# A change to a kernel

A Trainium2 kernel in Tile for eight cores. Each change is traced through the code before it is run; then its result is given, and at the end why.

## The inputs

From the reference program:

~~~python
kernel_name = 'mk_macaron_d1_jaxref_r4_77af8a'
~~~

The reference program's inputs, by name, type and shape, before any split over the cores:

~~~text
L0_attn_hidden_states: bfloat16 [8, 512, 256]
L0_attn_Wq: bfloat16 [256, 256]
L0_attn_bq: bfloat16 [256]
L0_attn_Wk: bfloat16 [256, 256]
L0_attn_bk: bfloat16 [256]
L0_attn_Wv: bfloat16 [256, 256]
L0_attn_bv: bfloat16 [256]
L0_attn_Wo: bfloat16 [256, 256]
L0_attn_bo: bfloat16 [256]
L0_attn_pos_bias: bfloat16 [16, 128, 128]
L0_ffn_macro_w: bfloat16 [256, 4]
L0_ffn_micro_w: bfloat16 [4, 256, 2]
L0_ffn_gate_w: bfloat16 [8, 256, 512]
L0_ffn_up_w: bfloat16 [8, 256, 512]
L0_ffn_down_w: bfloat16 [8, 512, 256]
~~~

## The kernel

This version passes the check below. Parts that the changes do not touch are left out, as marked.

~~~python
import concourse.bass as bass
import concourse.tile as tile
from concourse import mybir
BF = mybir.dt.bfloat16
F16 = mybir.dt.float16
F32 = mybir.dt.float32
I32 = mybir.dt.int32
ALU = mybir.AluOpType
ACT = mybir.ActivationFunctionType
AX = mybir.AxisListType.X
C1, C2 = 96, 104
CM = 104
def input_shard_spec():
    return {"L0_attn_hidden_states": (("core_a", "core_b", "hbm"), None, None)}
def kernel(tc, ins, outs):
    nc = tc.nc
    V, S, G, T = nc.vector, nc.scalar, nc.gpsimd, nc.tensor
# ... lines 18 to 24 left out
    ):
        def pair():
            return pp.tile([128, 2, 512], F32, name="pair", bufs=2)
        def bank():
            return pp.tile([128, 512], F32, name="bank", bufs=2)
        def accb():
            return pp.tile([128, 512], F32, name="accb", bufs=2)
        xb = [cp.tile([128, 2, 256], BF, name=f"xb{h}") for h in range(2)]
        xr = x_in.rearrange("(t p) d -> p t d", p=128)
        nc.sync.dma_start(out=xb[0][:], in_=xr[:, 0:2, :])
        wma = cp.tile([128, 2, 4], BF, name="wma")
        nc.scalar.dma_start(out=wma[:], in_=W["ffn_macro_w"].rearrange("(k p) g -> p k g", p=128))
        wmi = cp.tile([128, 8, 2], BF, name="wmi")
        nc.scalar.dma_start(out=wmi[:], in_=W["ffn_micro_w"].rearrange("g (k p) e -> p (g k) e", p=128))
        wmi_k = wmi[:].rearrange("p (g k) e -> p k g e", k=2)
        nc.sync.dma_start(out=xb[1][:], in_=xr[:, 2:4, :])
        gw = [[cp.tile([128, 2, 512], BF, name=f"gw{g}{e}") for e in range(2)] for g in range(4)]
        uw = [[cp.tile([128, 2, 512], BF, name=f"uw{g}{e}") for e in range(2)] for g in range(4)]
        dw = [[cp.tile([128, 4, 256], BF, name=f"dw{g}{e}") for e in range(2)] for g in range(4)]
        for g in range(4):
            for e in range(2):
                nc.sync.dma_start(out=gw[g][e][:], in_=W["ffn_gate_w"][2 * g + e].rearrange("(k p) f -> p k f", p=128))
                nc.sync.dma_start(out=uw[g][e][:], in_=W["ffn_up_w"][2 * g + e].rearrange("(k p) f -> p k f", p=128))
                nc.sync.dma_start(out=dw[g][e][:], in_=W["ffn_down_w"][2 * g + e].rearrange("(k p) d -> p k d", p=128))
        wq = cp.tile([128, 2, 256], BF, name="wq")
        wk = cp.tile([128, 2, 256], BF, name="wk")
        wv = cp.tile([128, 2, 256], BF, name="wv")
        wo = cp.tile([128, 2, 256], BF, name="wo")
        for t, n in ((wq, "attn_Wq"), (wk, "attn_Wk"), (wv, "attn_Wv"), (wo, "attn_Wo")):
            nc.sync.dma_start(out=t[:], in_=W[n].rearrange("(k p) d -> p k d", p=128))
        bvec_b = cp.tile([128, 3, 2], BF, name="bvec_b")
        for i, n in enumerate(("attn_bq", "attn_bk", "attn_bv")):
            nc.sync.dma_start(out=bvec_b[:, i, :], in_=W[n].rearrange("(k p) -> p k", p=128))
        bo_b = cp.tile([128, 256], BF, name="bo_b")
        nc.sync.dma_start(out=bo_b[:], in_=W["attn_bo"][None, :].broadcast_to([128, 256]))
        bias_b = cp.tile([128, 16, 128], BF, name="bias_b")
# ... lines 61 to 67 stand in the diff
        mode = {"now": False}
        class Res:
            def __init__(self, kind):
                self.kind, self.frees, self.tile = kind, 0, None
        class Op:
            pass
        def op(eng, dur, fn, deps=(), alloc=(), free=(), after=()):
            o = Op()
            o.cand = [(e, d) for e, d in zip(eng, dur)] if isinstance(eng, (list, tuple)) else [(eng, dur)]
            o.fn, o.deps, o.after = fn, [d for d in deps if d is not None], list(after)
            o.alloc = [alloc] if isinstance(alloc, Res) else list(alloc)
            o.free = [free] if isinstance(free, Res) else list(free)
            for r in o.free:
                r.frees += 1
            o.end = None
            o.idx = len(ops)
            if mode["now"]:
                if fn:
                    o.eng, o.end = o.cand[0][0], 0.0
                    fn(ENG[o.eng])
                return o
            ops.append(o)
            return o
        def arrival(t):
            o = op("D", 0.0, None)
            o.end, o.eng = t, "D"
            return o
        def run_order():
            avail = {k: [0.0] * n for k, n in slots.items()}
            free_at = {"PE": 1.0, "V": 1.0, "S": 1.0, "G": 1.0}
            todo = [o for o in ops if o.end is None]
            order = []
            users = {}
            for o in ops:
                for d in o.deps:
                    users.setdefault(d.idx, []).append(o)
            for o in reversed(ops):
                o.tail = max([u.tail for u in users.get(o.idx, [])], default=0.0) + min(d for _, d in o.cand) + 0.15
            for o in ops:
                o.rank = -o.tail if RANK else o.idx
            while todo:
                best = None
                for o in todo:
                    if any(d.end is None for d in o.deps) or any(d.end is None for d in o.after):
# ... lines 112 to 115 left out
                    for d in o.deps:
# ... lines 117 to 124 left out
                if best is None:
                    print({k: [r.kind + str(o.idx) for o in order for r in o.alloc if r.frees and r.kind == k] for k in slots})
                    print([(o.idx, [r.kind for r in o.alloc]) for o in todo if all(d.end is not None for d in o.deps)])
                    print([(o.idx, [a.idx for a in o.after if a.end is None]) for o in todo if any(d.end is None for d in o.after)])
                assert best is not None, "no operation can be placed"
                _, o, e, s, d = best
# ... lines 131 to 135 left out
                for r in o.free:
# ... lines 137 to 154 left out
        def copy(e, out, in_):
            if e is S:
                S.copy(out, in_)
# ... lines 158 to 161 left out
        S.activation(out=warm[:], in_=warm[:], func=ACT.Silu)
        onesb = cp.tile([128, 128], BF, name="onesb")
# ... lines 164 to 166 left out
        identb = cp.tile([128, 128], BF, name="identb")
        G.affine_select(out=identb[:], in_=onesb[:], pattern=[[1, 128]], compare_op=ALU.is_equal, fill=0.0, base=0, channel_multiplier=-1)
        pw_i = cp.tile([128, 4], I32, name="pw_i")
        G.iota(pw_i[:], [[-1, 4]], base=4, channel_multiplier=0)
        tri16 = cp.tile([128, 128], F16, name="tri16")
        G.affine_select(out=tri16[:], in_=onesb[:], pattern=[[1, 128]], compare_op=ALU.is_gt, fill=0.0, base=0, channel_multiplier=-1)
        pw = cp.tile([128, 4], F32, name="pw")
        G.tensor_copy(pw[:], pw_i[:])
        iota_i = cp.tile([128, 4 * CM], I32, name="iota_i")
        G.iota(iota_i[:], [[1, 4 * CM]], base=0, channel_multiplier=0)
        base = {}
        for C in (C1, C2):
            b_i = cp.tile([1, 8], I32, name=f"b_i{C}")
# ... lines 180 to 188 left out
        par_i = cp.tile([128, 2], I32, name="par_i")
        G.iota(par_i[:], [[16, 2]], base=16, channel_multiplier=1)
        V.tensor_scalar(out=par_i[:], in0=par_i[:], scalar1=4, scalar2=1, op0=ALU.logical_shift_right, op1=ALU.bitwise_and)
# ... lines 192 to 198 left out
        G.memset(rcnt[64:128, 6:7], 1.0)
        vw = [cp.tile([128, 16, 17], F16, name=f"vw{w}") for w in range(7)]
        for w in range(7):
            G.memset(vw[w][:, :, 16:17], 1.0)
        ncs = cp.tile([128, 12], F32, name="ncs")
        aX = [arrival(2.6), arrival(4.0)]
        aR = arrival(3.9)
        aG, aU, aD = {}, {}, {}
        tt = 4.6
        for g in range(4):
            for e in range(2):
                for dst in (aG, aU, aD):
                    tt += 0.794
                    dst[g, e] = arrival(tt)
        aW = arrival(tt + 2.0)
        aB = arrival(tt + 5.2)
        names = iter(range(100000))
        def new(shape, dt, n):
            return cp.tile(shape, dt, name=f"{n}_{next(names)}")
        def router_mm(out, xT_k, k, start, stop):
            T.matmul(out[:, 0:4], lhsT=xT_k, rhs=wma[:, k, :], start=start, stop=stop, skip_group_check=True)
            T.matmul(out[:, 4:12].rearrange("p (g e) -> p g e", e=2), lhsT=xT_k, rhs=wmi_k[:, k], start=False, stop=stop, skip_group_check=True)
        rcs = Res("bank")
        def f_cs(_):
            b = bank(rcs)
            for k in range(2):
                T.matmul(b[:, 0:4], lhsT=onesb[:], rhs=wma[:, k, :], start=(k == 0), stop=(k == 1), skip_group_check=True)
            for k in range(2):
                T.matmul(b[:, 4:12].rearrange("p (g e) -> p g e", e=2), lhsT=onesb[:], rhs=wmi_k[:, k], start=(k == 0), stop=(k == 1), skip_group_check=True)
        o_cs = op("PE", 0.11, f_cs, [aR], alloc=rcs)
        o_ncs = op("V", 0.08, lambda e: V.tensor_scalar(out=ncs[:], in0=rcs.tile[:, 0:12], scalar1=-1.0, scalar2=None, op0=ALU.mult), [o_cs], free=rcs)
        def stats(xt, mv, t, deps):
# ... lines 231 to 248 stand in the diff
            for t in range(2):
                def f(e, t=t):
                    e.tensor_scalar(out=out16[:, t, :], in0=xt[:, t, :], scalar1=mv[:, t, 0:1], scalar2=rstd[:, t:t + 1], op0=ALU.subtract, op1=ALU.mult)
                res.append(op(eng, [{"V": 0.26, "G": 0.6}[x] for x in eng], f, deps))
            return res
        def logits_b16(xt, lg, mv, dx, dst):
            r1, r2 = Res("bank"), Res("bank")
            def f(e):
                tv = bank(r1)[:].bitcast(BF)
                for t in range(2):
                    for k in range(2):
                        T.transpose(tv[:, (2 * t + k) * 128:(2 * t + k + 1) * 128], xt[:, t, k * 128:(k + 1) * 128], identb[:])
            o = op("PE", 0.43, f, [dx], alloc=r1)
            xT = new([128, 4, 128], BF, "xT")
            o = op("S", 0.48, lambda e: S.copy(xT[:].rearrange("p a b -> p (a b)"), r1.tile[:].bitcast(BF)[:, 0:512]), [o], free=r1)
            def f2(e):
                r_ps = bank(r2)
                for t in range(2):
                    for k in range(2):
                        router_mm(r_ps[:, t * 12:(t + 1) * 12], xT[:, 2 * t + k, :], k, t == 0 and k == 0, k == 1)
            o = op("PE", 0.22, f2, [o, aR], alloc=r2)
            def f3(e):
                for t in range(2):
                    V.scalar_tensor_tensor(out=lg[:, t, :], in0=ncs[:], scalar=mv[:, t, 0:1], in1=r2.tile[:, t * 12:(t + 1) * 12], op0=ALU.mult, op1=ALU.add)
            return op("V", 0.29, f3, [o, o_ncs] + dst, free=r2)
        def logits_f32(xt, t, lg, mv, dx, dst):
            r1, r2 = Res("bank"), Res("bank")
            def f(e):
                b = bank(r1)
                for k in range(2):
                    T.transpose(b[:, k * 128:(k + 1) * 128], xt[:, t, k * 128:(k + 1) * 128], ident32[:])
            o = op("PE", 0.6, f, [dx], alloc=r1)
            hi = new([128, 2, 128], F16, "hi")
            lo = new([128, 2, 128], F16, "lo")
            oh = op("S", 0.3, lambda e: S.copy(hi[:].rearrange("p a b -> p (a b)"), r1.tile[:, 0:256]), [o], free=r1)
            ol = op("V", 0.33, lambda e: V.tensor_tensor(out=lo[:].rearrange("p a b -> p (a b)"), in0=r1.tile[:, 0:256], in1=hi[:].rearrange("p a b -> p (a b)"), op=ALU.subtract), [oh], free=r1)
# ... lines 285 to 290 left out
            return op("V", 0.15, lambda e: V.scalar_tensor_tensor(out=lg[:, t, :], in0=ncs[:], scalar=mv[:, t, 0:1], in1=r2.tile[:, 0:12], op0=ALU.mult, op1=ALU.add), [o] + dst, free=r2)
# ... lines 292 to 298 left out
        def route(xt, lg, mv, C, dlg, dst, xeng):
# ... lines 300 to 305 left out
            mx, gm, slot, wm = (new([128, 2, 1], F32, n) for n in ("mx", "gm", "slot", "wm"))
            ge = new([128, 2, 4], F32, "ge")
            oh = new([128, 2, 4], F16, "oh")
            junk = new([128, 2, 4], F32, "junk")
            xn = new([128, 2, 256], F16, "xn")
            P = new([128, 2, NS], F16, "P")
            xg = st.xg = new([128, 2, NS], F16, "xg")
            o_mx = op("V", 0.08, lambda e: V.tensor_reduce(out=mx[:], in_=lg[:, :, 0:4], axis=AX, op=ALU.max), dlg)
            def f(e):
                for t in range(2):
                    V.scalar_tensor_tensor(out=ge[:, t, :], in0=lg[:, t, 0:4], scalar=mx[:, t, :], in1=pw[:], op0=ALU.is_ge, op1=ALU.mult)
            o = op("V", 0.27, f, [o_mx])
            o = op("V", 0.08, lambda e: V.tensor_reduce(out=gm[:], in_=ge[:], axis=AX, op=ALU.max), [o])
            o_oh = op("V", 0.08, lambda e: V.tensor_tensor(out=oh[:], in0=ge[:], in1=gm[:].broadcast_to([128, 2, 4]), op=ALU.is_equal), [o])
# ... lines 320 to 328 left out
            def f(e):
                for t in range(2):
                    V.scalar_tensor_tensor(out=junk[:, t, :], in0=r.tile[:, 4 * t:4 * t + 4], scalar=1.0, in1=oh[:, t, :], op0=ALU.mult, op1=ALU.mult, accum_out=slot[:, t, :])
            o_sl = op("V", 0.16, f, [o], free=r)
            st.o_cm = op("V", 0.08, lambda e: V.tensor_reduce(out=cmax[:, st.n:st.n + 1], in_=r.tile[:, 8:12], axis=AX, op=ALU.max), [o], free=r)
            rstd, o_r = rsqrt(mv, dst)
            o_xn = normalise(xn, xt, mv, rstd, [o_r], xeng)
            o_P = []
            for t in range(2):
                o_P.append(op("V", 0.23, lambda e, t=t: V.tensor_scalar(out=P[:, t, :], in0=iota16[:, 0:NS], scalar1=slot[:, t, :], scalar2=None, op0=ALU.is_equal), [o_sl]))
            st.o_xg = []
            for k in range(2):
                rg = Res("bank")
                def f(e, k=k, rg=rg):
                    b = bank(rg)
                    for t in range(2):
                        T.matmul(b[:, 0:NS], lhsT=xn[:, t, k * 128:(k + 1) * 128], rhs=P[:, t, :], start=(t == 0), stop=(t == 1))
                o = op("PE", mmt(2, NS), f, o_xn + o_P, alloc=rg)
                st.o_xg.append(op(["V", "S"], [0.46, 0.38], lambda e, k=k, rg=rg: copy(e, xg[:, k, :], rg.tile[:, 0:NS]), [o], free=rg))
            rp = Res("bank")
            def f(e):
                pv = bank(rp)[:].bitcast(F16)
                for g in range(4):
                    for t in range(2):
                        T.transpose(pv[0:C, g * 256 + t * 128:g * 256 + (t + 1) * 128], P[:, t, g * C:(g + 1) * C], ident16[:])
            o = op("PE", 0.6, f, o_P, alloc=rp)
            Pt = st.Pt = new([128, 4, 256], F16, "Pt")
            st.o_Pt = op(["S", "V"], [0.9, 1.1], lambda e: copy(e, Pt[0:C].rearrange("p a b -> p (a b)"), rp.tile[:].bitcast(F16)[0:C, 0:1024]), [o], free=rp)
            s3 = new([128, 2, 3], F32, "s3")
            m4 = new([128, 2, 2, 4], F32, "m4")
            sg = new([128, 2, 3], F32, "sg")
            den = new([128, 2, 2], F32, "den")
            we = new([128, 2, 2], F16, "we")
            w1 = op("G", 0.13, lambda e: G.tensor_copy(s3[:, :, 0:1], mx[:]), [o_mx])
            def f(e):
                for t in range(2):
                    G.tensor_tensor(out=m4[:, t], in0=lg[:, t, 4:12].rearrange("p (g e) -> p e g", e=2), in1=oh[:, t, :].unsqueeze(1).broadcast_to([128, 2, 4]), op=ALU.mult)
            w2 = op("G", 0.32, f, [o_oh])
            w2 = op("V", 0.085, lambda e: V.tensor_reduce(out=s3[:, :, 1:3], in_=m4[:], axis=AX, op=ALU.add), [w2])
            w2 = op("G", 0.15, lambda e: G.tensor_tensor(out=s3[:], in0=s3[:], in1=rstd[:].unsqueeze(2).broadcast_to([128, 2, 3]), op=ALU.mult), [w1, w2, o_r])
            w2 = op("S", 0.1, lambda e: S.activation(out=sg[:], in_=s3[:], func=ACT.Tanh, scale=0.5), [w2])
            w2 = op("G", 0.16, lambda e: G.tensor_scalar(out=sg[:], in0=sg[:], scalar1=0.5, scalar2=0.5, op0=ALU.mult, op1=ALU.add), [w2])
            def f(e):
                G.tensor_scalar(out=den[:, :, 0:1], in0=sg[:, :, 0:1], scalar1=1e-9, scalar2=None, op0=ALU.add)
# ... lines 373 to 379 stand in the diff
                G.tensor_scalar(out=wm[:], in0=wm[:], scalar1=0.5, scalar2=None, op0=ALU.mult)
                G.tensor_tensor(out=we[:], in0=sg[:, :, 1:3], in1=wm[:].broadcast_to([128, 2, 2]), op=ALU.mult)
            w2 = op("G", 1.0, f, [w2])
            rw = Res("bank")
            def f(e):
                b = bank(rw)
                for g in range(4):
                    for t in range(2):
                        T.matmul(b[0:C, 2 * g:2 * g + 2], lhsT=P[:, t, g * C:(g + 1) * C], rhs=we[:, t, :], start=(t == 0), stop=(t == 1))
            o = op("PE", 0.25, f, [w2] + o_P, alloc=rw)
            wsl = st.wsl = new([128, 8], F32, "wsl")
            st.o_wsl = op("V", 0.075, lambda e: V.tensor_copy(wsl[0:C, :], rw.tile[0:C, 0:8]), [o], free=rw)
            return st
        def experts(st, g, racc, deps=()):
            C, xg = st.C, st.xg
            sl = slice(g * C, (g + 1) * C)
            ry, ryt = Res("bank"), Res("y")
            yt = {}
            dn, silus = [], []
            for e in range(2):
                rgu, ra, rh = Res("pair"), Res("a"), Res("h")
                at = {}
                def fg(_, e=e, rgu=rgu):
                    gu = pair(rgu)
                    for f in range(4):
                        for k in range(2):
                            T.matmul(gu[:, 0, f * C:(f + 1) * C], lhsT=gw[g][e][:, k, f * 128:(f + 1) * 128], rhs=xg[:, k, sl], start=(k == 0), stop=(k == 1))
                def fu(_, e=e, rgu=rgu):
                    for f in range(4):
                        for k in range(2):
                            T.matmul(rgu.tile[:, 1, f * C:(f + 1) * C], lhsT=uw[g][e][:, k, f * 128:(f + 1) * 128], rhs=xg[:, k, sl], start=(k == 0), stop=(k == 1))
                og = op("PE", mmt(8, C), fg, [aG[g, e]] + st.o_xg, alloc=rgu, after=st.gchain[-1:])
                st.gchain.append(og)
                ou = op("PE", mmt(8, C), fu, [aU[g, e], og])
                def fs(_, rgu=rgu, at=at):
                    at["a"] = hp.tile([128, 4 * CM], F16, name="a")
                    S.activation(out=at["a"][:, 0:4 * C], in_=rgu.tile[:, 0, 0:4 * C], func=ACT.Silu)
                def fm(_, rgu=rgu, at=at):
                    at["h"] = hp.tile([128, 4 * CM], F16, name="h")
                    V.tensor_tensor(out=at["h"][:, 0:4 * C], in0=at["a"][:, 0:4 * C], in1=rgu.tile[:, 1, 0:4 * C], op=ALU.mult)
                os = op("S", 0.06 + 4 * C * 0.00083, fs, [og] + list(deps), alloc=ra)
                om = op("V", 0.065 + 4 * C * 0.00104, fm, [os, ou], alloc=rh, free=[rgu, ra])
                def fd(_, e=e, at=at):
                    if e == 0:
                        bank(ry)
                    for f in range(4):
                        T.matmul(ry.tile[0:C, e * 256:(e + 1) * 256], lhsT=at["h"][:, f * C:(f + 1) * C], rhs=dw[g][e][:, f, :], start=(f == 0), stop=(f == 3))
                dn.append(op("PE", mmt(4, 256), fd, [om, aD[g, e]] + dn, alloc=[ry] if e == 0 else [], free=rh, after=[st.o_wsl, st.o_Pt] + st.dchain[-1:]))
                st.dchain.append(dn[-1])
                silus.append(os)
            def fy0(_):
                yt["y0"] = hp.tile([128, 256], F32, name="y0")
                S.activation(out=yt["y0"][0:C, :], in_=ry.tile[0:C, 0:256], func=ACT.Copy, scale=st.wsl[0:C, 2 * g:2 * g + 1])
            def fy(_):
                yt["y"] = hp.tile([128, 256], F16, name="y")
                V.scalar_tensor_tensor(out=yt["y"][0:C, :], in0=ry.tile[0:C, 256:512], scalar=st.wsl[0:C, 2 * g + 1:2 * g + 2], in1=yt["y0"][0:C, :], op0=ALU.mult, op1=ALU.add)
            o = op("S", 0.36, fy0, dn + [st.o_wsl], alloc=ryt)
            o = op("V", 0.4, fy, [o], free=ry)
            def fc(_):
                if racc.tile is None:
                    accb(racc)
                for t in range(2):
                    T.matmul(racc.tile[:, t * 256:(t + 1) * 256], lhsT=st.Pt[0:C, g, t * 128:(t + 1) * 128], rhs=yt["y"][0:C, :], start=(g == 0 and t == 0), stop=(g == 3), skip_group_check=True)
            oc = op("PE", mmt(2, 256), fc, [o, st.o_Pt, getattr(racc, "lastop", None)], alloc=[racc] if g == 0 else [], free=ryt)
            racc.lastop = oc
            return silus, oc
        xnT = cp.tile([128, 2, 512], F16, name="xnT")
        q16 = cp.tile([128, 2, 512], F16, name="q16")
        kz = [cp.tile([128, 2, 512], F16, name=f"kz{i}") for i in range(2)]
        x1 = [cp.tile([128, 2, 256], F32, name=f"x1_{h}") for h in range(2)]
# ... lines 450 to 457 stand in the diff
        bvrep = cp.tile([128, 2, 128], BF, name="bvrep")
        st1 = []
        for hf in range(2):
            lg = new([128, 2, 12], F32, "lg")
            mv = new([128, 2, 2], F32, "mv")
            ds = [stats(xb[hf][:, t, :], mv, t, [aX[hf]]) for t in range(2)]
            dl = logits_b16(xb[hf], lg, mv, aX[hf], ds)
            st1.append(route(xb[hf], lg, mv, C1, [dl], ds, ["V"] if hf == 0 else ["G"]))
        def f_bias_consts(_):
            G.tensor_copy(bvec[:], bvec_b[:])
            G.tensor_scalar(out=bq4[:], in0=bvec[:, 0, :], scalar1=0.25, scalar2=None, op0=ALU.mult)
            for i in range(2):
                G.tensor_tensor(out=bke[:, i, :], in0=bvec[:, 1, :], in1=em[:, i:i + 1].broadcast_to([128, 2]), op=ALU.mult)
            G.tensor_copy(bvrep[:], bvec_b[:, 2, :].unsqueeze(2).broadcast_to([128, 2, 128]))
        o_bc = op("G", 0.8, f_bias_consts, [aW])
        rbo = Res("bank")
        def f_bo(_):
            b = bank(rbo)
            for c in range(2):
                T.matmul(b[:, 0:256], lhsT=bvrep[:, c, :], rhs=wo[:, c, :], start=(c == 0), stop=(c == 1))
        o_bo = op("PE", 0.27, f_bo, [o_bc], alloc=rbo)
        o_bo = op("V", 0.33, lambda e: V.tensor_tensor(out=boT[:], in0=rbo.tile[:, 0:256], in1=bo_b[:], op=ALU.add), [o_bo], free=rbo)
        racc1 = [Res("acc") for _ in range(2)]
        silu1, o_x1 = [], {}
        o_vw = {}
        o_qk = {}
        o_x1b = {}
        def residual1(hf, oc):
            res = []
            for t in range(2):
                res.append(op("V", 0.33, lambda e, t=t: V.tensor_tensor(out=x1[hf][:, t, :], in0=xb[hf][:, t, :], in1=racc1[hf].tile[:, t * 256:(t + 1) * 256], op=ALU.add), [oc], free=racc1[hf]))
            o_x1[hf] = res
        def kz_copy(e, out, in_, c, i):
            if e is S:
                S.activation(out=out, in_=in_, func=ACT.Identity, bias=bke[:, i, c:c + 1], scale=em[:, i:i + 1])
            else:
                V.tensor_scalar(out=out, in0=in_, scalar1=bvec[:, 1, c:c + 1], scalar2=em[:, i:i + 1], op0=ALU.add, op1=ALU.mult)
        def attn_proj(hf):
            mv = new([128, 2, 2], F32, "mv")
            ds = [stats(x1[hf][:, t, :], mv, t, [o_x1[hf][t]]) for t in range(2)]
            rstd, o_r = rsqrt(mv, ds)
            xn2 = new([128, 2, 256], F16, "xn2")
            dg = new([128, 2, 128], F16, "dg")
            o_xn, o_dg = [], []
            for t in range(2):
                o_xn.append(op(["V", "G"], [0.3, 0.6], lambda e, t=t: e.tensor_scalar(out=xn2[:, t, :], in0=x1[hf][:, t, :], scalar1=mv[:, t, 0:1], scalar2=None, op0=ALU.subtract), [ds[t]]))
                o_dg.append(op("V", 0.1, lambda e, t=t: e.tensor_scalar(out=dg[:, t, :], in0=ident16[:], scalar1=rstd[:, t:t + 1], scalar2=None, op0=ALU.mult), [o_r]))
            o_x1b[hf] = op("G", 1.2, lambda e: G.tensor_tensor(out=x1[hf][:], in0=x1[hf][:], in1=boT[:].unsqueeze(1).broadcast_to([128, 2, 256]), op=ALU.add), o_xn + [o_bo])
# ... lines 506 to 513 left out
            o_xT = op(["S", "V"], [0.5, 0.6], lambda e: copy(e, xnT[:, :, tok], rt.tile[:].rearrange("p (k t) -> p k t", k=2)), [o], free=rt)
            o_qk[hf] = []
            for c in range(2):
# ... lines 517 to 524 left out
                def f(e, c=c, rq=rq):
                    if e is S:
                        S.activation(out=q16[:, c, tok], in_=rq.tile[:, 0:256], func=ACT.Identity, bias=bq4[:, c:c + 1], scale=0.25)
                    else:
                        V.tensor_scalar(out=q16[:, c, tok], in0=rq.tile[:, 0:256], scalar1=bvec[:, 0, c:c + 1], scalar2=0.25, op0=ALU.add, op1=ALU.mult)
                    for i in range(2):
                        kz_copy(e, kz[i][:, c, tok], rq.tile[:, 256:512], c, i)
                o_qk[hf].append(op("S" if c == 0 else "V", 0.95 if c == 0 else 1.25, f, [o, o_bc], free=rq))
            for w in ((0, 1, 2) if hf == 0 else (3, 4, 5, 6)):
# ... lines 534 to 539 left out
                o_vw[w] = op(["S", "V"], [0.33, 0.33], lambda e, w=w, rv=rv: copy(e, vw[w][:, :, 0:16], rv.tile[:, 0:256].rearrange("p (h d) -> p h d", d=16)), [o], free=rv)
        last = {}
        for hf, g in FFN1_ORDER:
            s, oc = experts(st1[hf], g, racc1[hf])
            silu1 += s
            if g == 3:
                residual1(hf, oc)
            if (hf, g) == (0, 3):
                attn_proj(0)
        o_te = op("S", 1.35, lambda e: S.activation(out=warm[:], in_=warm[:], func=ACT.Exp), after=silu1)
# ... lines 550 to 553 left out
        def window(w):
# ... lines 555 to 558 left out
            for j2 in range(2):
# ... lines 560 to 576 left out
                def f(e, rs=rs, tt=tt):
                    tt["pe"] = hp.tile([128, 2, 4, 128], BF, name="pe")
                    S.activation(out=tt["pe"][:].rearrange("p j c q -> p (j c q)"), in_=rs.tile[:].rearrange("p a b -> p (a b)"), func=ACT.Exp)
                oe = op("S", 0.92, f, [o, o_te], alloc=rpe, free=rs)
# ... lines 581 to 588 left out
                pvs.append(op("PE", 0.25, f, [oe, o_vw[w]] + pvs, alloc=[ro] if j2 == 0 else [], free=rpe, after=chain_v[-1:]))
                chain_v.append(pvs[-1])
            def f(e):
                V.reciprocal(out=rden[:, w], in_=ro.tile[:, 0:272].rearrange("p (h d) -> p h d", d=17)[:, :, 16:17])
            o = op("V", 0.1, f, pvs)
            r_on[w] = Res("on")
            def f(e):
                on_t[w] = hp.tile([128, 16, 16], F16, name="on")
                V.scalar_tensor_tensor(out=on_t[w][:], in0=ro.tile[:, 0:272].rearrange("p (h d) -> p h d", d=17)[:, :, 0:16], scalar=rcnt[:, w:w + 1], in1=rden[:, w].broadcast_to([128, 16, 16]), op0=ALU.mult, op1=ALU.mult)
            o_on[w] = op("V", 0.36, f, [o], alloc=r_on[w], free=ro)
        o_x2 = {}
        def merge(t):
# ... lines 601 to 612 left out
            o = op("PE", 0.27, f, [o_on[w] for w in ws], alloc=rc, free=[r_on[w] for w in ws])
            o = op(["S", "V"], [0.3, 0.33], lambda e: copy(e, ctxT[:, :, t * 128:(t + 1) * 128], rc.tile[:, 0:256].rearrange("p (c q) -> p c q", c=2)), [o], free=rc)
# ... lines 615 to 617 left out
                    T.matmul(b[:, 0:256], lhsT=ctxT[:, c, t * 128:(t + 1) * 128], rhs=wo[:, c, :], start=(c == 0), stop=(c == 1))
            o = op("PE", mmt(2, 256), f, [o], alloc=rw)
            o_x2[t] = op("V", 0.33, lambda e: V.tensor_tensor(out=x2[t // 2][:, t % 2, :], in0=x1[t // 2][:, t % 2, :], in1=rw.tile[:, 0:256], op=ALU.add), [o, o_x1b[t // 2]], free=rw)
        lg2 = [new([128, 2, 12], F32, "lg") for _ in range(2)]
        mv2 = [new([128, 2, 2], F32, "mv") for _ in range(2)]
        o_lg2, o_st2 = {}, {}
        def tile2(t):
            hf, t_ = t // 2, t % 2
            o_st2[t] = stats(x2[hf][:, t_, :], mv2[hf], t_, [o_x2[t]])
            o_lg2[t] = logits_f32(x2[hf], t_, lg2[hf], mv2[hf], o_x2[t], [o_st2[t]])
        st2 = []
        def route2(hf):
            st2.append(route(x2[hf], lg2[hf], mv2[hf], C2, [o_lg2[2 * hf], o_lg2[2 * hf + 1]], [o_st2[2 * hf], o_st2[2 * hf + 1]], ["V", "G"]))
        attn_proj(1)
        window(0)
        window(1)
        merge(0)
        tile2(0)
        window(2)
        window(3)
        merge(1)
        tile2(1)
        route2(0)
        window(4)
        window(5)
        merge(2)
        tile2(2)
        window(6)
        merge(3)
        tile2(3)
        route2(1)
        o_ts = op("S", 1.35, lambda e: S.activation(out=warm[:], in_=warm[:], func=ACT.Silu), after=exps)
        for hf in range(2):
# ... lines 651 to 663 stand in the diff
        k2 = op("V", 0.2, lambda e: V.tensor_reduce(out=sm[:, 1:2], in_=rall, axis=AX, op=ALU.min), list(o_on.values()))
        k1 = op("G", 0.18, lambda e: G.tensor_scalar(out=sm[:, 0:1], in0=sm[:, 0:1], scalar1=1e30, scalar2=None, op0=ALU.is_le), [k1])
        k2 = op("G", 0.18, lambda e: G.tensor_scalar(out=sm[:, 1:2], in0=sm[:, 1:2], scalar1=1e-30, scalar2=None, op0=ALU.is_ge), [k2])
        k1 = op("G", 0.15, lambda e: G.tensor_tensor(out=okp[:], in0=sm[:, 0:1], in1=sm[:, 1:2], op=ALU.mult), [k1, k2])
        rk = Res("bank")
        k1 = op("PE", 0.03, lambda e: T.matmul(bank(rk)[:, 0:1], lhsT=ones16[:], rhs=okp[:], start=True, stop=True), [k1], alloc=rk)
        k1 = op("V", 0.08, lambda e: V.tensor_scalar(out=fl[:, 4:5], in0=rk.tile[:, 0:1], scalar1=127.5, scalar2=None, op0=ALU.is_lt), [k1], free=rk)
        k2 = op("V", 0.08, lambda e: V.tensor_tensor(out=fl[:, 0:4], in0=cmax[:], in1=caps[:], op=ALU.is_gt), [st.o_cm for st in routes])
        op("V", 0.08, lambda e: V.tensor_reduce(out=flag[:], in_=fl[:], axis=AX, op=ALU.max), [k1, k2])
        ET = mybir.EngineType
        with tc.manual_schedule(engines={ET.PE, ET.Activation, ET.DVE, ET.Pool}):
# ... lines 675 to 696 stand in the diff
            xn = new([128, 2, 256], F16, "xn")
            normalise(xn, xt, mvs, rstd, [], ["V"])
            b = bank(Res("bank"))
            bv = b[:].bitcast(F16)
            for k in range(2):
                for t in range(2):
                    T.transpose(bv[:, k * 256 + t * 128:k * 256 + (t + 1) * 128], xn[:, t, k * 128:(k + 1) * 128], ident16[:])
            xT = new([128, 2, 256], F16, "xTs")
            V.tensor_copy(xT[:].rearrange("p k t -> p (k t)"), bv[:, 0:512])
            oh, w8, we = routing_weights(lgs, rstd)
            for t in range(2):
                V.tensor_copy(res[:, t, :], xt[:, t, :])
            for g in range(4):
                for e in range(2):
                    gp, up = pair(Res("pair")), pair(Res("pair"))
                    for dst, wt in ((gp, gw), (up, uw)):
                        for f in range(4):
                            for k in range(2):
                                T.matmul(dst[:, f // 2, (f % 2) * 256:(f % 2 + 1) * 256], lhsT=wt[g][e][:, k, f * 128:(f + 1) * 128], rhs=xT[:, k, :], start=(k == 0), stop=(k == 1))
                    a = hp.tile([128, 4, 256], F16, name="pe")
                    S.activation(out=a[:].rearrange("p (b f) t -> p b (f t)", b=2), in_=gp[:], func=ACT.Silu)
                    h = hp.tile([128, 4, 256], F16, name="pe")
                    V.tensor_tensor(out=h[:].rearrange("p (b f) t -> p b (f t)", b=2), in0=a[:].rearrange("p (b f) t -> p b (f t)", b=2), in1=up[:], op=ALU.mult)
                    y = bank(Res("bank"))
                    for t in range(2):
                        for f in range(4):
                            T.matmul(y[:, t * 256:(t + 1) * 256], lhsT=h[:, f, t * 128:(t + 1) * 128], rhs=dw[g][e][:, f, :], start=(f == 0), stop=(f == 3), skip_group_check=True)
                    for t in range(2):
                        V.scalar_tensor_tensor(out=res[:, t, :], in0=y[:, t * 256:(t + 1) * 256], scalar=w8[:, t, g, e:e + 1], in1=res[:, t, :], op0=ALU.mult, op1=ALU.add)
        def routing_weights(lg, rstd):
            mx, gm = (new([128, 2, 1], F32, n) for n in ("mx", "gm"))
            ge = new([128, 2, 4], F32, "ge")
            oh = new([128, 2, 4], F32, "oh")
            s3, sg = (new([128, 2, 3], F32, n) for n in ("s3", "sg"))
            m4 = new([128, 2, 2, 4], F32, "m4")
            den, we = (new([128, 2, 2], F32, n) for n in ("den", "we"))
            w8 = new([128, 2, 4, 2], F32, "w8")
            V.tensor_reduce(out=mx[:], in_=lg[:, :, 0:4], axis=AX, op=ALU.max)
            for t in range(2):
                V.scalar_tensor_tensor(out=ge[:, t, :], in0=lg[:, t, 0:4], scalar=mx[:, t, :], in1=pw[:], op0=ALU.is_ge, op1=ALU.mult)
            V.tensor_reduce(out=gm[:], in_=ge[:], axis=AX, op=ALU.max)
            V.tensor_tensor(out=oh[:], in0=ge[:], in1=gm[:].broadcast_to([128, 2, 4]), op=ALU.is_equal)
            V.tensor_copy(s3[:, :, 0:1], mx[:])
            for t in range(2):
                V.tensor_tensor(out=m4[:, t], in0=lg[:, t, 4:12].rearrange("p (g e) -> p e g", e=2), in1=oh[:, t, :].unsqueeze(1).broadcast_to([128, 2, 4]), op=ALU.mult)
            V.tensor_reduce(out=s3[:, :, 1:3], in_=m4[:], axis=AX, op=ALU.add)
            V.tensor_tensor(out=s3[:], in0=s3[:], in1=rstd[:].unsqueeze(2).broadcast_to([128, 2, 3]), op=ALU.mult)
            S.activation(out=sg[:], in_=s3[:], func=ACT.Tanh, scale=0.5)
            V.tensor_scalar(out=sg[:], in0=sg[:], scalar1=0.5, scalar2=0.5, op0=ALU.mult, op1=ALU.add)
            V.tensor_scalar(out=den[:, :, 0:1], in0=sg[:, :, 0:1], scalar1=1e-9, scalar2=None, op0=ALU.add)
            V.scalar_tensor_tensor(out=den[:, :, 1:2], in0=sg[:, :, 1:2], scalar=1e-9, in1=sg[:, :, 2:3], op0=ALU.add, op1=ALU.add)
            V.reciprocal(out=den[:], in_=den[:])
            V.scalar_tensor_tensor(out=mx[:], in0=sg[:, :, 0:1], scalar=0.5, in1=den[:, :, 0:1], op0=ALU.mult, op1=ALU.mult)
            V.tensor_tensor(out=mx[:], in0=mx[:], in1=den[:, :, 1:2], op=ALU.mult)
            V.tensor_tensor(out=we[:], in0=sg[:, :, 1:3], in1=mx[:].broadcast_to([128, 2, 2]), op=ALU.mult)
            for t in range(2):
                V.tensor_tensor(out=w8[:, t], in0=oh[:, t, :].unsqueeze(2).broadcast_to([128, 4, 2]), in1=we[:, t, :].unsqueeze(1).broadcast_to([128, 4, 2]), op=ALU.mult)
            return oh, w8, we
        def safe_window(w):
            tok = slice(64 * w, 64 * w + 128)
            o_ps = accb(Res("acc"))
            for j in range(4):
                r = slice(32 * j, 32 * j + 32)
                s_ps = bank(Res("bank"))
                for ci in range(4):
                    c, i = ci // 2, ci % 2
                    T.matmul(s_ps[:, ci * 128:(ci + 1) * 128], lhsT=identb[:], rhs=bias_b[:, 8 * c + 2 * j + i, :], start=(ci == 0), stop=False, skip_group_check=True)
                for ci in range(4):
                    c, i = ci // 2, ci % 2
                    T.matmul(s_ps[:, ci * 128:(ci + 1) * 128], lhsT=q16[r, c, tok], rhs=kz[i][r, c, tok], start=False, stop=(ci == 3), skip_group_check=True)
                nm = hp.tile([128, 4, 1], F32, name="nm")
                V.tensor_reduce(out=nm[:], in_=s_ps[:].rearrange("p (h k) -> p h k", h=4), axis=AX, op=ALU.max)
                V.tensor_scalar(out=nm[:], in0=nm[:], scalar1=-1.0, scalar2=None, op0=ALU.mult)
                p = hp.tile([128, 4, 128], F16, name="a")
                for ci in range(4):
                    S.activation(out=p[:, ci, :], in_=s_ps[:, ci * 128:(ci + 1) * 128], func=ACT.Exp, bias=nm[:, ci, :])
                t_ps = bank(Res("bank"))
                tv = t_ps[:].bitcast(F16)
                for ci in range(4):
                    T.transpose(tv[:, ci * 128:(ci + 1) * 128], p[:, ci, :], ident16[:])
                pt = hp.tile([128, 4, 128], F16, name="h")
                V.tensor_copy(pt[:].rearrange("p h q -> p (h q)"), tv[:, 0:512])
                for ci in range(4):
                    h = 8 * (ci // 2) + 2 * j + ci % 2
                    T.matmul(o_ps[:, h * 17:(h + 1) * 17], lhsT=pt[:, ci, :], rhs=vw[w][:, h, :], start=True, stop=True, skip_group_check=True)
            ov = o_ps[:, 0:272].rearrange("p (h d) -> p h d", d=17)
# ... lines 783 to 789 stand in the diff
                xf = new([128, 2, 256], F32, "xf")
                V.tensor_copy(xf[:], xb[hf][:])
                lgs, mvs = new([128, 2, 12], F32, "lg"), new([128, 2, 2], F32, "mv")
                for t in range(2):
                    stats(xf[:, t, :], mvs, t, [])
                    logits_f32(xf, t, lgs, mvs, None, [])
                dense_ffn(xf, x1[hf], hf, lgs, mvs, [])
            o_x1 = {hf: [None, None] for hf in range(2)}
            for hf in range(2):
                attn_proj(hf)
            for w in range(7):
                safe_window(w)
                if w in (1, 3, 5):
                    merge(w // 2)
            merge(3)
            for hf in range(2):
                xo = new([128, 2, 256], F32, "xo")
# ... lines 807 to 812 stand in the diff
~~~

## The check

Each version is built for the chip and then run in the instruction-level simulator with its race detector on. The run must end, and the outputs must be finite and agree with the reference within bounds. A version can fail by a data race, a semaphore race, a deadlock, NaN or inf, wrong values, a read of memory that it has not written, or a refusal by the build. The simulator fills memory that was never written with NaN and refuses most reads of bytes that still belong to an earlier tile. Tile gives a tile its slot at its first write; tiles of one tag take their slots in the order in which the code first writes them, while other ready work may be reordered; a deadlock over slots is found when the kernel is built.

## Change 1, to the kernel above

~~~diff
--- before.py
+++ after.py
@@ -61,7 +61,7 @@
         nc.sync.dma_start(out=bias_b[:], in_=W["attn_pos_bias"].rearrange("h q k -> q h k"))
         ops = []
         RANK = False
-        FFN1_ORDER = ((0, 0), (1, 0), (0, 1), (0, 2), (1, 1), (0, 3), (1, 2), (1, 3))
+        FFN1_ORDER = ((0, 0), (0, 1), (0, 2), (0, 3), (1, 0), (1, 1), (1, 2), (1, 3))
         slots = {"pair": 2, "bank": 2, "acc": 2, "a": 4, "h": 4, "pe": 4, "pm": 4, "y": 4, "on": 4}
         LAT = {"PE": 0.25, "V": 0.13, "S": 0.13, "G": 0.13, "D": 0.0}
         ENG = {"V": V, "S": S, "G": G, "PE": T}
@@ -231,18 +231,14 @@
             st = new([128, 6], F32, "st")
             o = op("V", 0.34, lambda e: V.bn_stats(out=st[:], in_=xt), deps)
             return op("V", 0.075, lambda e: V.bn_aggr(out=mv[:, t, :], in_=st[:]), [o])
+        mhalf = cp.tile([128, 2], F32, name="mhalf")
+        G.memset(mhalf[:], -0.5)
+        mone = cp.tile([128, 2, 2], F32, name="mone")
+        G.memset(mone[:], -1.0)
         def rsqrt(mv, deps):
-            d = 0.075
-            rstd, var, half, sq = (new([128, 2], F32, n) for n in ("rstd", "var", "half", "sq"))
-            sh = new([128, 2], I32, "sh")
-            o1 = op("V", d, lambda _: V.tensor_scalar(out=var[:].unsqueeze(2), in0=mv[:, :, 1:2], scalar1=1e-5, scalar2=None, op0=ALU.add), deps)
-            o2 = op("V", d, lambda _: V.tensor_scalar(out=sh[:], in0=var[:].bitcast(I32), scalar1=1, scalar2=None, op0=ALU.logical_shift_right), [o1])
-            o3 = op("V", d, lambda _: V.tensor_scalar(out=half[:], in0=var[:], scalar1=-0.5, scalar2=None, op0=ALU.mult), [o1])
-            o = op("V", d, lambda _: V.tensor_scalar(out=rstd[:].bitcast(I32), in0=sh[:], scalar1=-1.0, scalar2=1597463007.0, op0=ALU.mult, op1=ALU.add), [o2])
-            for _ in range(2):
-                o = op("V", d, lambda _: V.tensor_tensor(out=sq[:], in0=rstd[:], in1=rstd[:], op=ALU.mult), [o])
-                o = op("V", d, lambda _: V.tensor_tensor(out=sq[:], in0=sq[:], in1=half[:], op=ALU.mult), [o, o3])
-                o = op("V", d, lambda _: V.scalar_tensor_tensor(out=rstd[:], in0=sq[:], scalar=1.5, in1=rstd[:], op0=ALU.add, op1=ALU.mult), [o])
+            rstd, var = (new([128, 2], F32, n) for n in ("rstd", "var"))
+            o = op("G", 0.15, lambda _: G.tensor_scalar(out=var[:].unsqueeze(2), in0=mv[:, :, 1:2], scalar1=1e-5, scalar2=None, op0=ALU.add), deps)
+            o = op("G", 0.15, lambda _: G.tensor_tensor(out=rstd[:], in0=var[:], in1=mhalf[:], op=ALU.pow), [o])
             return rstd, o
         def normalise(out16, xt, mv, rstd, deps, eng):
             res = []
@@ -373,7 +369,7 @@
                 G.tensor_tensor(out=den[:, :, 1:2], in0=sg[:, :, 1:2], in1=sg[:, :, 2:3], op=ALU.add)
                 G.tensor_scalar(out=den[:, :, 1:2], in0=den[:, :, 1:2], scalar1=1e-9, scalar2=None, op0=ALU.add)
             w2 = op("G", 0.6, f, [w2])
-            w2 = op("V", 0.09, lambda e: V.reciprocal(out=den[:], in_=den[:]), [w2])
+            w2 = op("G", 0.17, lambda e: G.tensor_tensor(out=den[:], in0=den[:], in1=mone[:], op=ALU.pow), [w2])
             def f(e):
                 G.tensor_tensor(out=wm[:], in0=sg[:, :, 0:1], in1=den[:, :, 0:1], op=ALU.mult)
                 G.tensor_tensor(out=wm[:], in0=wm[:], in1=den[:, :, 1:2], op=ALU.mult)
@@ -450,8 +446,8 @@
         x2 = [cp.tile([128, 2, 256], F32, name=f"x2_{h}") for h in range(2)]
         ctxT = cp.tile([128, 2, 512], F16, name="ctxT")
         boT = cp.tile([128, 256], F32, name="boT")
-        outb = [cp.tile([128, 2, 256], BF, name=f"outb{h}") for h in range(2)]
-        every = [cp.tile([128, 8, 2, 256], BF, name=f"every{h}") for h in range(2)]
+        outb = [[cp.tile([128, 256], BF, name=f"outb{h}{t}") for t in range(2)] for h in range(2)]
+        every = [[cp.tile([128, 8, 256], BF, name=f"every{h}{t}") for t in range(2)] for h in range(2)]
         bvec = cp.tile([128, 3, 2], F32, name="bvec")
         bq4 = cp.tile([128, 2], F32, name="bq4")
         bke = cp.tile([128, 2, 2], F32, name="bke")
@@ -651,13 +647,13 @@
             racc = Res("acc")
             for g in range(4):
                 _, oc = experts(st2[hf], g, racc, [o_ts])
-            op("V", 0.6, lambda e, hf=hf, racc=racc: V.tensor_tensor(out=outb[hf][:], in0=x2[hf][:], in1=racc.tile[:].rearrange("p (t d) -> p t d", t=2), op=ALU.add), [oc], free=racc)
+            for t in range(2):
+                op("V", 0.33, lambda e, t=t, hf=hf, racc=racc: V.tensor_tensor(out=outb[hf][t][:], in0=x2[hf][:, t, :], in1=racc.tile[:, t * 256:(t + 1) * 256], op=ALU.add), [oc], free=racc)
         sm = cp.tile([128, 2], F32, name="sm")
         okp = cp.tile([128, 1], F16, name="okp")
         fl = cp.tile([128, 5], F32, name="fl")
         flag = cp.tile([128, 1], F32, name="flag")
         flag8 = cp.tile([128, 8, 1], F32, name="flag8")
-        flag1 = cp.tile([128, 1], F32, name="flag1")
         flag_i = cp.tile([128, 1], I32, name="flag_i")
         rall = rden[:].rearrange("p w h o -> p (w h o)")
         k1 = op("V", 0.2, lambda e: V.tensor_reduce(out=sm[:, 0:1], in_=rall, axis=AX, op=ALU.max), list(o_on.values()))
@@ -675,22 +671,23 @@
             for o in run_order():
                 o.fn(ENG[o.eng])
         def collect(hf):
-            with tc.collective(replica_groups=[list(range(8))], shared_outs=[every[hf][:]], sems=1) as cc:
-                (recv,) = cc.sems
-                inc = cc.remote_dma_broadcast_einops(every[hf][:], outb[hf][:], remote_sem=recv, repeat="R p t d -> S p R t d")
-                cc.wait_inc(recv, inc, acquire=[every[hf][:]])
+            with tc.collective(replica_groups=[list(range(8))], shared_outs=[e[:] for e in every[hf]], sems=2) as cc:
+                incs = [cc.remote_dma_broadcast_einops(every[hf][t][:], outb[hf][t][:], remote_sem=cc.sems[t], repeat="R p d -> S p R d") for t in range(2)]
+                for t in range(2):
+                    cc.wait_inc(cc.sems[t], incs[t], acquire=[every[hf][t][:]])
             for t in range(2):
                 for q in range(2):
                     nc.sync.dma_start(
                         out=outs[0][4 * q:4 * q + 4, (2 * hf + t) * 128:(2 * hf + t + 1) * 128, :].rearrange("b p d -> p b d"),
-                        in_=every[hf][:, 4 * q:4 * q + 4, t, :])
+                        in_=every[hf][t][:, 4 * q:4 * q + 4, :])
         with tc.collective(replica_groups=[list(range(8))], shared_outs=[flag8[:]], sems=1) as cc:
             (recv,) = cc.sems
             inc = cc.remote_dma_broadcast_einops(flag8[:], flag[:], remote_sem=recv, repeat="R p f -> S p R f")
             cc.wait_inc(recv, inc, acquire=[flag8[:]])
-        V.tensor_reduce(out=flag1[:], in_=flag8[:].rearrange("p r f -> p (r f)"), axis=AX, op=ALU.max)
-        V.tensor_copy(flag_i[:], flag1[:])
         collect(0)
+        G.tensor_tensor(out=flag8[:, 0:4], in0=flag8[:, 0:4], in1=flag8[:, 4:8], op=ALU.add)
+        G.tensor_tensor(out=flag8[:, 0:2], in0=flag8[:, 0:2], in1=flag8[:, 2:4], op=ALU.add)
+        G.tensor_tensor(out=flag_i[:], in0=flag8[:, 0], in1=flag8[:, 1], op=ALU.add)
         collect(1)
         def dense_ffn(xt, res, hf, lgs, mvs, ds):
             rstd, _ = rsqrt(mvs, ds)
@@ -783,7 +780,7 @@
             V.reciprocal(out=rden[:, w], in_=ov[:, :, 16:17])
             on_t[w] = hp.tile([128, 16, 16], F16, name="on")
             V.scalar_tensor_tensor(out=on_t[w][:], in0=ov[:, :, 0:16], scalar=rcnt[:, w:w + 1], in1=rden[:, w].broadcast_to([128, 16, 16]), op0=ALU.mult, op1=ALU.mult)
-        fv = nc.values_load(flag_i[0:1, 0:1], min_val=0, max_val=1)
+        fv = nc.values_load(flag_i[0:1, 0:1], min_val=0, max_val=8)
         with tc.If(fv > 0):
             mode["now"] = True
             for hf in range(2):
@@ -807,6 +804,7 @@
                 for t in range(2):
                     tile2(2 * hf + t)
                 dense_ffn(x2[hf], xo, hf, lg2[hf], mv2[hf], [])
-                V.tensor_copy(outb[hf][:], xo[:])
+                for t in range(2):
+                    V.tensor_copy(outb[hf][t][:], xo[:, t, :])
             for hf in range(2):
                 collect(hf)
~~~

### Trace

1. Hunks in order.
 - `FFN1_ORDER`: the four groups of half 0 now come before half 1. It touches op indices and demand on `pair`, `bank`, `acc`, `a`, `h`, `y`.
 - `rsqrt`: nine V ops plus the `sh`, `half`, `sq` tiles become two G ops, with constants `mhalf` [128,2] and `mone` [128,2,2].
 - `route`: the reciprocal of `den` moves from V to G as a power.
 - `outb`, `every`: split per token tile t.
 - Final add: one op becomes two, both freeing `racc`.
 - `flag1` goes.
 - `collect`: two broadcasts on two semaphores in one collective.
 - Flag reduction: three G adds on `flag8`, placed after `collect(0)`.
 - `values_load`: bound 8. The fallback copies per t.

2. Order. Does the new sequence lose a definition? The loop runs `(0,0)`, `(0,1)`, `(0,2)`, `(0,3)`. On the fourth trip `residual1(0, oc)` sets `o_x1[0]`, then `attn_proj(0)` reads it. Trips five to eight take half 1, and the last calls `residual1(1, oc)`. `attn_proj(1)` comes later and reads `o_x1[1]`. In `experts`, `start=(g == 0 and t == 0)` needs g=0 first within each half, and `racc.lastop` chains g. Both halves still run 0,1,2,3, so the accumulator's bits are cleared once and then added to.

3. Order and slots. Can the placement stall on `bank` or `pair`? Each half holds at most one partly built `ry` per dchain, because `after=[...] + st.dchain[-1:]` orders the down matmuls and e=1 of a group directly follows e=0. Two halves can hold both bank slots, each waiting on its e=1 `h`. Gate matmuls run in gchain order, so the e=1 `pair` of a held group is requested before any later group of that half. A pair is released by `om`, which needs an `a` and an `h`, four slots each. Trying to fill `h` against it: half 0 with e=0 placed and its e=1 missing leaves later `h` tiles of half 0 only if their `og` came earlier, which the chain forbids. An `om` may overtake by readiness, but the weight arrivals are in (g,e) order too. The picker's tie-break lies in left-out lines, so the placement cannot be replayed exactly. What prints gives no cycle, and `acc` needs two slots for two halves.

4. New `rsqrt`. Who writes the operands? `G.memset(mhalf[:], -0.5)` and `G.memset(mone[:], -1.0)` stand in the body before the scheduled block, so they are emitted before any op in it runs. `var` is written by the first op as [128,2,1] through `unsqueeze(2)` against `mv[:, :, 1:2]`, also [128,2,1]. `rstd` is [128,2], as are `var` and `mhalf`. The second op depends on the first, and the callers in the scheduled block, `route` and `attn_proj`, depend on the returned `o`. All operands sit in SBUF, which GpSimd may reach; the Trainium skill's PSUM page bars it only from PSUM.

5. Values there. Variance plus 1e-5 is positive, so the power -0.5 is finite. The bit trick with two Newton steps is replaced by a direct power, which is no less accurate in form. Whether the Pool engine accepts the power operator is not stated in the Trainium skill; this stays the open legality point. Consecutive G instructions here work partition by partition, so core k reads what core k wrote, which avoids the cross-core staleness that the skill's GPSIMD page warns about.

6. `den`. `G.tensor_tensor(out=den[:], in0=den[:], in1=mone[:], op=ALU.pow)`: shapes are [128,2,2] on all three. The f before writes `den[:, :, 0:1]` and `1:2`, the first a sigmoid value plus 1e-9, the second the sum of two sigmoid values plus 1e-9, so both are positive. The following f reads both after `[w2]`. In-place use is an exact overlap.

7. Final add. Does `free=racc` twice free the slot early? `r.frees += 1` runs per op, giving 2, and `residual1` already declares two frees on one accumulator. Columns `t*256:(t+1)*256` for t=0,1 cover 512 fp32, which is the full bank. Each out is [128,256] and each `x2[hf][:, t, :]` is [128,256].

8. Split broadcast. The source `outb[hf][t]` [128,256] with `R p d -> S p R d` fits `every[hf][t]` [128,8,256], the same form as the flag's `R p f -> S p R f`. Could one semaphore satisfy the other's wait? Broadcast t posts on `cc.sems[t]`, and `cc.wait_inc(cc.sems[t], incs[t], acquire=[every[hf][t][:]])` pairs the index both times. Two streams on one semaphore is the DMA page's hazard (one semaphore per in-flight slot); with `sems=2` it does not arise. Both sends are issued before either wait, so no core withholds its second send until it has received.

9. Output DMAs. For q=0 the source is `every[hf][t][:, 0:4, :]`, for q=1 `4:8`, each [128,4,256], against `outs` 4q to 4q+4, 128 tokens, rearranged to p b d. Four DMAs per half cover 8×256 rows, as before. Bytes per partition in `every`: 2×8×256×2 = 8192 per half, unchanged.

10. Flag sum. `flag8` is [128,8,1]. The first add takes 0:4 plus 4:8, the second 0:2 plus 2:4, the third `flag8[:, 0]` plus `flag8[:, 1]`, each [128,1], into int32 `flag_i`. Is 0..8 right? `flag` is the maximum of comparison results, so 0 or 1; eight of them sum to at most 8 and convert exactly. `fv > 0` holds exactly when the old maximum was 1. Reads and in-place writes are of bytes that `acquire=[flag8[:]]` has handed over, so Tile orders G after the arrival, and no later collective sends into `flag8`.

11. Moved flag work. Sitting after `collect(0)`, can it hold up a peer? The adds wait only on flag arrivals, and every core sends its flag before `collect(0)`. Even if G's queue carries collective work, all cores follow the same sequence. `values_load` follows the third add, which writes partition 0 of `flag_i`. No reader of `flag1` remains.

12. Fallback. `V.tensor_copy(outb[hf][t][:], xo[:, t, :])` gives [128,256] both sides. A second `collect` reuses `every` while earlier output DMAs may be reading it; declaring all of it in `shared_outs` leaves both per-t tiles known to the collective. With `mode["now"]`, `op` takes `o.cand[0][0]`, "G", whose lambdas ignore the argument, so `rsqrt` works inline.

13. Weighing. No printed line leaves an access unordered, unwritten or misshaped. The riskiest new access is the in-place add into a shared buffer, closed by `cc.wait_inc(recv, inc, acquire=[flag8[:]])`. What is left is the power operator on Pool and the unseen placement rule. The forecast is that the version will pass, with a build refusal as the likeliest alternative.

Verdict before the run: it passes the check (chance of passing: 77 in 100).

### Result

The version was refused by the build.

~~~text
AssertionError: tensor_tensor on nc.gpsimd: an integer add needs in0, in1 and out of one dtype, got dt.float32, dt.float32 and dt.int32 (neuron-cc: NCC_EBIR028 "Integer TensorTensor operation add requires matching dtypes for all operands"); convert first, or use nc.vector.tensor_tensor
~~~

## Trying a fix

The build refuses a Pool `tensor_tensor` add whose operand dtypes are float32, float32 and int32. The only printed line with that combination is the third flag add: `flag8` is F32, so `in0=flag8[:, 0]` and `in1=flag8[:, 1]` are float32, while `out=flag_i[:]` is I32. The change set it off: before it, V reduced into F32 `flag1` and a separate `V.tensor_copy` converted. Step 10 took the int32 output as a conversion and checked only that 0 to 8 is exact. The sum can stay in one dtype, with a separate conversion after it. Adding into `flag8[:, 0]` and then copying on G needs no new tile and keeps the flag work on Pool, as the change intended; the message's Vector alternative would put it back on V. No other printed G add mixes in an integer output.

~~~diff
--- before.py
+++ after.py
@@ -688,5 +688,6 @@
         G.tensor_tensor(out=flag8[:, 0:4], in0=flag8[:, 0:4], in1=flag8[:, 4:8], op=ALU.add)
         G.tensor_tensor(out=flag8[:, 0:2], in0=flag8[:, 0:2], in1=flag8[:, 2:4], op=ALU.add)
-        G.tensor_tensor(out=flag_i[:], in0=flag8[:, 0], in1=flag8[:, 1], op=ALU.add)
+        G.tensor_tensor(out=flag8[:, 0], in0=flag8[:, 0], in1=flag8[:, 1], op=ALU.add)
+        G.tensor_copy(flag_i[:], flag8[:, 0])
         collect(1)
         def dense_ffn(xt, res, hf, lgs, mvs, ds):
~~~

All three adds are now float32 throughout, and the copy converts a whole number from 0 to 8 exactly. `G.tensor_copy(pw[:], pw_i[:])` already converts on Pool in the other direction. Each core works on its own partitions, and the in-place overlap is exact. The scheduled block with the power operations was emitted before the refused line, so those calls were accepted when traced. Risks left are the split collectives and the fallback, which the refusal may have hidden. Chance of passing: 84 in 100.

The patched version passed the check.

The run confirms that the version builds and passes once the last add stays in float32 and a Pool copy converts it; the patched version was not run on a chip. The patch cures the fault for the check. It gives up only the fold of the conversion into the add, one more Pool instruction, and keeps the rest of the change. A Vector add, which the message offers, is another place to mend; no run tried it.

## Why change 1 failed

The deciding rule comes from the message: on `nc.gpsimd`, a `tensor_tensor` add with an int32 output must have a single dtype throughout. The Trainium skill's GPSIMD page describes the exact, wrapping integer add as the form whose inputs and output share one 32-bit integer dtype. Before the change these lines were protected by a Vector reduction that stayed in float32 and a Vector copy that alone did the conversion.

On a chip. The build refuses this version, so no program exists and nothing reaches a chip.

The trace in hindsight. Step 10 went wrong. It noted "into int32 `flag_i`" and then asked only whether the values 0..8 convert exactly, not whether a Pool add of float32 inputs may write an int32 output. The GPSIMD page's one-dtype form of the integer add should have raised that question. The diff also showed the removed `V.tensor_copy(flag_i[:], flag1[:])`, a conversion whose job the new add silently took over.

Steps 5 and 13 placed the build risk on the power operator instead. The patched version keeps the `ALU.pow` lines and passed, so the build accepts them.

Step 3 tried to settle slot placement with an argument it admitted it could not replay; the patched version keeps the same `FFN1_ORDER` and passed, so that order does place.

Step 1 also miscounted, without effect on the result: the old `rsqrt` had ten V ops, four before the loop and three in each of its two passes, not nine.

To carry over. When a change moves arithmetic onto GpSimd or folds a conversion into it, write down the dtype of `in0`, `in1` and `out` from their declarations: a `tensor_tensor` add there with an int32 output needs one dtype for all three, and one that mixes float32 inputs with an int32 output is refused, so convert in a separate copy.
